# A change to a kernel

A Trainium2 kernel in raw Bass. Each change is traced through the code before it is run; then its result is given, and at the end why.

## The inputs

From the reference program:

~~~python
kernel_name = 'mk_decoder_postln_d1_seqx_r8_bb5d4b'
~~~

The reference program's inputs, by name, type and shape:

~~~text
x: float32 [32, 64, 512]
ctx_4096: float32 [32, 64, 512]
L0_attn_Win: float32 [64, 512]
L0_attn_bin: float32 [64]
L0_attn_ln1_w: float32 [4, 64]
L0_attn_ln1_b: float32 [4, 64]
L0_attn_phz_re: float32 [4, 64]
L0_attn_phz_im: float32 [4, 64]
L0_attn_lc_re: float32 [4, 64]
L0_attn_lc_im: float32 [4, 64]
L0_attn_sc_lin: float32 [4, 64]
L0_attn_ln2_w: float32 [4, 64]
L0_attn_ln2_b: float32 [4, 64]
L0_attn_W1: float32 [4, 256, 64]
L0_attn_b1: float32 [4, 256]
L0_attn_W2: float32 [4, 64, 256]
L0_attn_b2: float32 [4, 64]
L0_attn_lnl_w: float32 [64]
L0_attn_lnl_b: float32 [64]
L0_attn_Wout: float32 [512, 64]
L0_attn_bout: float32 [512]
L0_ffn_weight: float32 [512, 512]
L0_ffn_bias: float32 [512]
~~~

## The kernel

This version passes the check below. Parts that the changes do not touch are left out, as marked.

~~~python
from contextlib import ExitStack
import concourse.bass as bass
import numpy as np
from concourse import mybir
ALU = mybir.AluOpType
ACT = mybir.ActivationFunctionType
AX_X = mybir.AxisListType.X
F32 = mybir.dt.float32
BF16 = mybir.dt.bfloat16
I32 = mybir.dt.int32
P = 128
NB = 32
L = 64
V = 512
D = 64
F = 256
DEPTH = 4
EPS = 1e-5
ROWS = NB * L
PAIRS = ROWS // P
LAST = PAIRS - 1
# ... lines 22 to 24 left out
N = 512
VC = V // P
BLK = 32
NBLK = V // BLK
TOP = 8
NG = VC * 2
SETS = 4
WROW = PAIRS - VC
MAGIC = 1.5 * 2.0 ** 22
# ... lines 34 to 38 left out
def correlation_matrices():
# ... lines 40 to 49 left out
    last = np.eye(L)[L - 1:]
    y, x, corr, back = forms(2 * np.pi * np.arange(1, 32) / L)
    cy = np.concatenate([y, one, alt, last])
    xq = np.concatenate([x, one, alt, zero])
# ... lines 54 to 59 left out
    on = nback / 2
    def both(c, of=(0, 1)):
        m = np.zeros((P, P))
        for s in of:
# ... lines 64 to 75 left out
    mats = [both(ctx, (0,)), both(ctx, (1,)), diagonal(ny[HEAD:]), both(xq),
# ... lines 77 to 88 left out
CTX_RING = 4
SLOTS = 2 * DEPTH
LANE_BANK = (6, 7, 5, 4)
def context_lanes():
    lanes, used = {}, [0] * len(LANE_BANK)
    for t in range(PAIRS):
# ... lines 95 to 99 left out
class Chain:
    def __init__(self, eng, sem):
        self.eng, self.sem, self.n = eng, sem, 0
    def __call__(self, ins):
        ins.then_inc(self.sem, 1)
        self.n += 1
        return self.n
    def wait(self, mark):
        self.eng.wait_ge(self.sem, mark)
    def then_wait(self, ins):
        self.wait(self(ins))
def build(nc, xT, x, ctx_in, consts_in, winT, w1T, w2T, woutT, cols, wq_in, rows, out):
    with ExitStack() as stack:
        def sb(name, shape, dt=F32):
            return stack.enter_context(nc.sbuf_tensor(name, shape, dt))
        def sem(name):
            return stack.enter_context(nc.semaphore(name))
        ps = stack.enter_context(nc.psum_tensor("ps", [P, 8 * N], F32))
        def bank(b):
            return ps[:, b * N:(b + 1) * N]
        ctxf = sb("ctxf", [P, PAIRS * 3 * N])
        X = sb("X", [P, PAIRS * N])
        big = sb("big", [P, 16 * N])
        H = sb("H", [P, HC])
        consts = sb("consts", [P, NMAT * P])
        ident_bf = sb("ident_bf", [P, P], BF16)
        ctx_ring = sb("ctx_ring", [P, CTX_RING * N])
        win_sb = sb("win_sb", [P, VC * D])
        w1d = sb("w1d", [P, DEPTH * F])
        w2_all = sb("w2_all", [P, DEPTH * 2 * D])
        woz = sb("woz", [P, 2 * V])
        ones = sb("ones", [SPLIT, P], BF16)
        wqT = sb("wqT", [P, VC * V], BF16)
        rows_sb = sb("rows_sb", [P, 2 * V])
        raw = sb("raw", [P, NCOLS])
        tab = sb("tab", [P, DEPTH * T_LEN])
        bc = sb("bc", [P, 1 + 8 + VC])
        base = sb("base", [P, DEPTH + 1])
        sm = sb("sm", [P, 24 * DEPTH])
        eps = sb("eps", [P, 1])
        lnv = sb("lnv", [P, 3 * SETS * 8])
        m8 = sb("m8", [P, 2 * NG * TOP])
        e8 = sb("e8", [P, NG * TOP])
        w8 = sb("w8", [P, NG * TOP])
        den = sb("den", [P, 3 * NG])
        qs = sb("qs", [P, 2 * 2 * NBLK])
# ... lines 146 to 152 stand in the diff
        hid = [piece(k) for k in (3, 11, 12, 13)]
        hid_last = [piece(4 + q) for q in range(4)]
        U1, U2 = piece(6), piece(7)
        SQ_LAST, RS_LAST = piece(13), piece(6)
        SQ, RS, XN = ([piece(k), piece(8 + k)] for k in range(3))
        VB, MB = piece(14), piece(15)
        HB = [bank(b) for b in (4, 2, 0, 5)]
        HB_LAST = [bank(b) for b in (2, 4, 7, 3)]
        XC = [bank(3), bank(1)]
        PQ = piece(0, 2)
        CR = [piece(2 + k) for k in range(2)]
        REST, G, PART, WN, WT = (piece(4 + k) for k in range(5))
        part = ctxf[0:SPLIT, (3 * PAIRS - 2) * N:(3 * PAIRS - 1) * N].bitcast(BF16)
        bias3 = win_sb[0:SPLIT, :].bitcast(BF16)
        PW = [piece(9 + k) for k in range(3)]
        JUNK = [piece(12), piece(13), PART]
        def mat(k):
            return consts[:, k * P:(k + 1) * P]
        s_cols, s_consts, s_mats, s_win_in, s_w2_in, s_wout_in, s_rows, s_x, s_xlate, s_wq_in = (
            sem(n) for n in ("s_cols", "s_consts", "s_mats", "s_win_in", "s_w2_in", "s_wout_in", "s_rows", "s_x",
                             "s_xlate", "s_wq_in"))
        s_w1 = [sem(f"s_w1_{k}") for k in range(DEPTH)]
        s_cform = [sem(f"s_cform{k}") for k in range(len(LANE_BANK))]
        s_fe = [sem(f"s_fe{k}") for k in range(len(LANE_BANK))]
        s_xt = [sem(f"s_xt{k}") for k in range(4)]
        s_ctx = [sem(f"s_ctx{k}") for k in range(CTX_RING)]
        s_dve, s_actc, s_pool = sem("s_dve"), sem("s_actc"), sem("s_pool")
        (s_zero, s_eps, s_mag, s_tanh, s_winc, s_bc, s_idb, s_winmm, s_b1, s_base, s_b1sum, s_w1s, s_sq1, s_var1, s_rs1, s_xn1, s_silu, s_scan,
         s_xc, s_sq2, s_var2, s_rs2, s_xn2, s_w2c, s_hidmm, s_act, s_mlp, s_hn) = (
            sem(n) for n in ("s_zero", "s_eps", "s_mag", "s_tanh", "s_winc", "s_bc", "s_idb", "s_winmm", "s_b1",
                             "s_base", "s_b1sum", "s_w1s", "s_sq1", "s_var1", "s_rs1", "s_xn1", "s_silu", "s_scan", "s_xc", "s_sq2", "s_var2",
                             "s_rs2", "s_xn2", "s_w2c", "s_hidmm", "s_act", "s_mlp", "s_hn"))
        s_amax, s_scaled, s_magic, s_qd, s_qt, s_qe = (
            [sem(f"{n}_{k}") for k in "wx"]
            for n in ("s_amax", "s_scaled", "s_magic", "s_qd", "s_qt", "s_qe"))
        (s_xb, s_xblate, s_y, s_q, s_pq, s_c, s_ce, s_m8, s_d8, s_e8, s_den, s_l8, s_gs, s_g, s_mr, s_wn, s_wt, s_wte,
         s_w, s_pw, s_o, s_bias, s_f, s_r2, s_out, s_store, s_brow) = (
# ... lines 190 to 195 stand in the diff
            return t[bass.ts(k + g * (PAIRS // 2), P), :]
        def row(n):
            return X[:, bass.ts(n, N)]
        def column(l, k):
            at = l * T_LEN + T_VEC + k
            return tab[:, at:at + 1]
        def context_copied(eng, copy, t, f):
            lane, before = LANES[t, f]
            eng.wait_ge(s_cform[lane], before + 1)
            copy(ctxf[:, (3 * t + f) * N:(3 * t + f + 1) * N], bank(LANE_BANK[lane])).then_inc(s_fe[lane], 1)
        def stats(k, n):
            return lnv[:, (SETS * k + n % SETS) * 8:(SETS * k + n % SETS + 1) * 8]
        def here(n):
            return 0 <= n < PAIRS
        block = stack.enter_context(nc.Block())
        @block.sync
        def _(sp):
            sp.dma_start(raw[:, :], cols).then_inc(s_cols, 16)
            sp.dma_start(win_sb[:, :].rearrange("p (c d) -> p c d", c=VC),
                         winT.rearrange("(c p) d -> p c d", p=P)).then_inc(s_win_in, 16)
            sp.dma_start(consts[:, IDENT * P:], consts_in[:, IDENT * P:]).then_inc(s_mats, 16)
            sp.dma_start(rows_sb[0:SPLIT, V:2 * V], rows[V:2 * V].partition_broadcast(SPLIT)).then_inc(s_brow, 16)
            for cc in range(2):
                for g in range(2):
                    k = 2 * cc + g
                    sp.dma_start(piece(4 * k, 4).rearrange("p (c r) -> p c r", c=VC),
                                 xT.rearrange("(c p) r -> p c r", p=P)[:, :, g * HC + cc * N:g * HC + (cc + 1) * N]
                                 ).then_inc(s_xt[k], 16)
            sp.dma_start(consts[:, 0:IDENT * P], consts_in[:, 0:IDENT * P]).then_inc(s_consts, 16)
            for r in range(2):
                sp.dma_start(ctx_ring[:, r * N:(r + 1) * N], pair_rows(ctx_in, r // 2, r % 2)).then_inc(s_ctx[r], 16)
            sp.dma_start(w2_all[:, :].rearrange("p (l d) -> p l d", d=D),
                         w2T.rearrange("(l p) d -> p l d", p=P)).then_inc(s_w2_in, 16)
            def layer_weights(l):
                for g in range(2):
                    sp.dma_start(w1d[g * D:(g + 1) * D, l * F:(l + 1) * F],
                                 w1T[bass.ts(l, D), :]).then_inc(s_w1[l], 16)
            for l in range(DEPTH):
                layer_weights(l)
            sp.dma_start(X[:, WROW * N:].rearrange("p (t k) -> p t k", t=VC),
                         wq_in.rearrange("(t p) k -> p t k", p=P)).then_inc(s_wq_in, 16)
            for r in range(2, 4):
                sp.dma_start(ctx_ring[:, r * N:(r + 1) * N], pair_rows(ctx_in, r // 2, r % 2)).then_inc(s_ctx[r], 16)
            sp.wait_ge(s_zero, 1)
            for g in range(2):
                sp.dma_start(woz[g * D:(g + 1) * D, g * V:(g + 1) * V], woutT).then_inc(s_wout_in, 16)
            sp.dma_start(rows_sb[:, 0:V], rows[0:V].partition_broadcast(P)).then_inc(s_rows, 16)
            def load_x(k0, k1, s):
                for g in range(2):
                    sp.dma_start(X[:, :].rearrange("p (k g c) -> p k g c", g=2, c=V)[:, k0:k1, g, :],
                                 x[g * HC + k0 * P:g * HC + k1 * P, :].rearrange("(k p) c -> p k c", p=P)
                                 ).then_inc(s, 16)
            load_x(0, WROW // 2, s_x)
            def context_rows(t):
                for f in range(3):
                    lane, before = LANES[t - CTX_RING, f]
                    sp.wait_ge(s_cform[lane], before + 1)
                r = t % CTX_RING
                sp.dma_start(ctx_ring[:, r * N:(r + 1) * N], pair_rows(ctx_in, t // 2, t % 2)).then_inc(s_ctx[r], 16)
            for t in range(CTX_RING, PAIRS):
# ... lines 256 to 264 stand in the diff
            mm = nc.tensor.matmul
            pe.wait_ge(s_mats, 16)
            pe.wait_ge(s_cols, 16)
            mm(bank(2)[:, 0:DEPTH], mat(CENTER), raw[:, B2 * DEPTH:(B2 + 1) * DEPTH], start=True, stop=True)
            mm(bank(2)[:, DEPTH:DEPTH + 1], mat(CENTER), raw[:, BIN:BIN + 1], start=True, stop=True,
               ).then_inc(s_bc, 1)
            pe.wait_ge(s_winc, 1)
            for cc in range(2):
                for g in range(2):
                    pe.wait_ge(s_xt[2 * cc + g], 16)
                for c in range(VC):
                    if cc == 1 and c == 2:
                        pe.wait_ge(s_sq1, 1)
                        mm(bank(0), mat(MEAN), SQ[0], start=True, stop=True).then_inc(s_var1, 1)
                    for g in range(2):
                        last = mm(XC[cc][g * D:(g + 1) * D, :], win_sb[:, c * D:(c + 1) * D],
                                  piece(4 * (2 * cc + g) + c), start=(c == 0), stop=(c == VC - 1),
                                  skip_group_check=True)
                last.then_inc(s_winmm, 1)
            def context_form(t, f):
# ... lines 285 to 289 left out
                mm(bank(LANE_BANK[lane]), mat((CY_0, CY_1, CY_C)[f])[half, :], ctx_ring[half, r * N:(r + 1) * N],
# ... lines 291 to 300 left out
            def projection(n):
                if here(n):
                    pe.wait_ge(s_hn, 1 if n < PAIRS // 2 else 2)
                    if n == 0:
                        pe.wait_ge(s_wout_in, 32)
                    if n >= 1:
                        pe.wait_ge(s_sum[0], n)
                    mm(bank(0), H[:, n // 2 * P:(n // 2 + 1) * P], woz[:, n % 2 * V:(n % 2 + 1) * V],
                       start=True, stop=True).then_inc(s_y, 1)
            def query_forms(n):
                if here(n):
                    pe.wait_ge(s_ln[0], n + 1)
                    for b in range(2):
                        if n >= 3:
                            pe.wait_ge(s_pw, 3 * n - 7 + b)
                        elif n >= 1:
                            pe.wait_ge(s_pq, 2 * n - 1 + b)
                        half = slice(b * L, (b + 1) * L)
                        mm(bank(5 + b)[0:EVEN, :], mat(XQ_A)[half, 0:EVEN], row(n)[half, :], start=True, stop=True
                           ).then_inc(s_q, 1)
            def correlation(n):
                if here(n):
                    pe.wait_ge(s_pq, 2 * n + 2)
                    if n == 0:
                        pe.wait_ge(s_act, 4 * SLOTS)
                    if n >= 1:
                        pe.wait_ge(s_ce, n)
                    for j in range(VC):
                        for b in range(2):
                            last = mm(ps[:, 2 * N + j * P + b * L:2 * N + j * P + (b + 1) * L],
                                      PQ[0:EVEN, b * N + j * P:b * N + (j + 1) * P], mat(IC_E)[0:EVEN, 0:L],
                                      start=True, stop=True)
                    last.then_inc(s_c, 1)
            def weights_to_time(n):
                if here(n):
# ... lines 336 to 344 stand in the diff
                                                   WN[:, j * P:(j + 1) * P], mat(IDENT))
                    last.then_inc(s_wt, 1)
            def weight_rest_forms(n):
                if here(n):
                    pe.wait_ge(s_wte, n + 1)
                    if n == 0:
                        pe.wait_ge(s_act, 4 * SLOTS)
                    if n >= 1:
                        pe.wait_ge(s_pw, 3 * n - 2)
                    mm(bank(7), mat(XW_C), WT, start=True, stop=True).then_inc(s_w, 1)
            def weight_forms(n):
                if here(n):
                    for b in range(2):
                        pe.wait_ge(s_pq, min(2 * n + 5 + b, 2 * PAIRS))
                        half = slice(b * L, (b + 1) * L)
                        mm(bank(5 + b), mat(XW_A)[half, :], WT[half, :], start=True, stop=True).then_inc(s_w, 1)
            def out_rest(n):
                if here(n):
                    pe.wait_ge(s_pw, 3 * n + 1)
                    if n == 0:
                        pe.wait_ge(s_rs1, SLOTS + 2)
                    if n >= 1:
                        pe.wait_ge(s_sum[1], n)
                        pe.wait_ge(s_amax[1], n)
                    mm(bank(4), mat(OI_C), PW[0], start=True, stop=False, skip_group_check=True)
            def out_even(n):
                if here(n):
                    for b in range(2):
                        pe.wait_ge(s_pw, 3 * n + 2 + b)
# ... lines 374 to 389 stand in the diff
                        pe.wait_ge(s_qe[0], VC)
# ... lines 391 to 400 stand in the diff
                for j in range(k):
                    mm(bank(0), ident_bf[:, :], wqT[:, j % VC * V:(j % VC + 1) * V], start=True, stop=True)
            def mixed(m):
                o, l = 1 - m % 2, (m - 1) // 2
                hs = hid_last if m == SLOTS else hid
                for j in range(2):
# ... lines 407 to 413 stand in the diff
                last.then_inc(s_mlp, 1)
            def slot(m):
                s, o, l = m % 2, 1 - m % 2, (m - 1) // 2
                first, second, early = m < SLOTS, m >= 1, m == SLOTS
                hb = HB_LAST if early else HB
                if second:
                    pe.wait_ge(s_sq1, m + 1)
                    mm(bank(0), mat(MEAN), SQ[s], start=True, stop=True).then_inc(s_var1, 1)
                    pe.wait_ge(s_scan, m)
                    mm(XC[o], mat(CENTER), U1, start=False, stop=False, skip_group_check=True).then_inc(s_xc, 1)
                    context_rest(2 * m - 1)
                    if m == 1:
                        pe.wait_ge(s_b1sum, 1)
                    pe.wait_ge(s_sq2, m)
                    mm(bank(2), mat(MEAN), SQ[o], start=True, stop=True).then_inc(s_var2, 1)
                if m == 0:
# ... lines 430 to 433 left out
                if m == 0:
                    pe.wait_ge(s_base, 1)
                    for k in range(DEPTH):
                        pe.wait_ge(s_w1[k], 32)
                        for j in range(2):
                            at = 8 + 2 * k + j
                            last = mm(bank(2)[:, at:at + 1], w1d[0:D, k * F + j * P:k * F + (j + 1) * P],
                                      raw[0:D, LN2_B * DEPTH + k:LN2_B * DEPTH + k + 1], start=True, stop=True)
                    last.then_inc(s_b1, 1)
# ... lines 443 to 446 left out
                if second:
                    pe.wait_ge(s_w1s, l + 1)
                    pe.wait_ge(s_xn2, m)
                    for j in range(2):
                        for g in range(2):
# ... lines 452 to 454 left out
                            mm(hb[2 * j + g], w1d[g * D:(g + 1) * D, l * F + j * P:l * F + (j + 1) * P],
# ... lines 456 to 459 left out
                    context_pair(2 * m + 1)
                if second and not early:
                    if m == 1:
                        pe.wait_ge(s_w2c, 1)
                    mixed(m)
            for m in range(SLOTS + 1):
                slot(m)
            for t in range(1, PAIRS + 11):
                weights_to_time(t - 7)
                out_even(t - 8)
                weight_rest_forms(t - 7)
                weight_forms(t - 7)
                feed_forward(t - 10)
                if t == LAST + 7:
                    pe.wait_ge(s_sum[0], PAIRS)
                if LAST + 7 <= t < LAST + 10:
# ... lines 476 to 482 stand in the diff
                    pe.wait_ge(s_sq1, SLOTS + 2)
                    mm(bank(4), mat(MEAN), SQ_LAST, start=True, stop=True).then_inc(s_var1, 1)
                quantized_to_channels(t - 9)
                if LAST + 7 <= t < LAST + 10:
                    kept_busy(DRAIN_BUSY[t - LAST - 7][1])
                out_rest(t - 7)
                projection(t)
                if t == 2:
                    mixed(SLOTS)
        @block.scalar
        def _(act):
            a = nc.scalar.activation
            nc.scalar.preload_act_table_set("silu_and_others")
            act.wait_ge(s_mag, 1)
            a(sm[:, 4 * DEPTH:5 * DEPTH], sm[:, 3 * DEPTH:4 * DEPTH], ACT.Sqrt).then_inc(s_tanh, 1)
            act.wait_ge(s_mag, 2)
# ... lines 499 to 502 left out
            def copy(to, of):
                return a(to, of, ACT.Copy)
            squared, scaled_by = {}, {}
            def squares(k, n):
                if here(n):
                    st = stats(k, n)
                    act.wait_ge(s_sum[k], n + 1)
                    if n:
                        chain.wait(squared[k, n - 1])
                    squared[k, n] = chain(a(JUNK[k], row(n), ACT.Square, bias=st[:, 0:1], scale=-float(V),
                                         accum_out=st[:, 2:3]))
                    chain(nc.scalar.mul(st[:, 1:2], st[:, 0:1], -1.0 / V))
            def inverse_root(k, n):
                st = stats(k, n)
                chain.wait(squared[k, n])
                chain.then_wait(a(st[:, 3:4], st[:, 2:3], ACT.Ln, bias=eps[:, :], scale=1.0 / V ** 3))
                return a(st[:, 4:5], st[:, 3:4], ACT.Exp, scale=-0.5)
            def factors(k, n):
                if here(n):
                    st = stats(k, n)
                    chain.then_wait(inverse_root(k, n))
                    scaled_by[k, n] = chain(a(st[:, 5:6], st[:, 1:2], ACT.Copy, scale=st[:, 4:5]))
            def last_factors(n):
                if here(n):
                    inverse_root(2, n).then_inc(s_r2, 1)
            def normalise(k, n):
                if here(n):
                    st = stats(k, n)
                    chain.wait(scaled_by[k, n])
                    a(row(n), row(n), ACT.Identity, bias=st[:, 5:6], scale=st[:, 4:5]).then_inc(s_ln[k], 1)
            def corr_out(n):
                if here(n):
# ... lines 535 to 538 left out
                    a(CR[n % 2], bank(2), ACT.Copy).then_inc(s_ce, 1)
            def top_exponentials(n):
                if here(n):
                    act.wait_ge(s_d8, n + 1)
                    a(e8[:, :], e8[:, :], ACT.Exp).then_inc(s_e8, 1)
            def log_sum(n):
                if here(n):
                    act.wait_ge(s_den, n + 1)
                    if n >= 1:
                        act.wait_ge(s_gs, n)
                    a(den[:, NG:2 * NG], den[:, 0:NG], ACT.Ln).then_inc(s_l8, 1)
            def probabilities(n):
                if here(n):
                    act.wait_ge(s_gs, n + 1)
                    a(w8[:, :], w8[:, :], ACT.Exp).then_inc(s_g, 1)
                    a(G, G, ACT.Exp).then_inc(s_g, 1)
            def weights_out(n):
                if here(n):
                    act.wait_ge(s_wt, n + 1)
                    if n >= 1:
# ... lines 559 to 569 stand in the diff
                hb, hs = (HB_LAST, hid_last) if early else (HB, hid)
                if m < 2:
                    act.wait_ge(s_base, 1)
                    act.wait_ge(s_winmm, m + 1)
                else:
                    act.wait_ge(s_base, 2)
                    act.wait_ge(s_mlp, m - 1)
                a(SQ[s], XC[s], ACT.Square, bias=base[:, m // 2:m // 2 + 1]).then_inc(s_sq1, 1)
                if second:
                    context_copied(act, copy, 2 * m - 1, 0)
                act.wait_ge(s_var1, m + 1)
                chain.then_wait(a(RS[s], bank(0), ACT.Ln, bias=eps[:, :]))
                a(RS[s], RS[s], ACT.Exp, scale=-0.5).then_inc(s_rs1, 1)
                if second:
                    act.wait_ge(s_xc, m)
                    a(SQ[o], XC[o], ACT.Square, bias=base[:, l:l + 1]).then_inc(s_sq2, 1)
                    context_copied(act, copy, 2 * m - 1, 2)
                    act.wait_ge(s_var2, m)
                    chain.then_wait(a(RS[o], bank(2), ACT.Ln, bias=eps[:, :]))
# ... lines 589 to 606 left out
            def weight_channels(l):
                act.wait_ge(s_qt[0], l + 1)
                a(wqT[:, :].rearrange("p (c n) -> p c n", c=VC)[:, :, bass.ts(l, P)],
                  bank(4 if l == VC - 1 else 2).bitcast(BF16)[:, 0:V].rearrange("p (c n) -> p c n", c=VC), ACT.Copy).then_inc(s_qe[0], 1)
            for m in range(SLOTS + 1):
                slot(m)
            for t in range(PAIRS + 10):
                squares(0, t)
                corr_out(t - 3)
                if t == 3:
                    weight_channels(VC - 1)
# ... lines 618 to 631 left out
                if t == 4:
                    act.wait_ge(s_var1, SLOTS + 2)
                    chain.then_wait(a(RS_LAST, bank(4), ACT.Ln, bias=eps[:, :]))
                    a(RS_LAST, RS_LAST, ACT.Exp, scale=-0.5).then_inc(s_rs1, 1)
                probabilities(t - 3)
        @block.gpsimd
        def _(pool):
            g_ = nc.gpsimd
            chain = Chain(pool, s_pool)
            g_.memset(woz[:, :], 0.0).then_inc(s_zero, 1)
            g_.memset(ones[:, :], 1.0)
            chain.then_wait(g_.memset(ends[:, :].bitcast(F32), 2.0 ** 127))
            def blocks(ap):
                return ap.rearrange("p (b k) -> p b k", k=BLK)
            def scaled(which, src, par, count):
                pool.wait_ge(s_amax[which], count)
                top = qs[:, 2 * par * NBLK:(2 * par + 1) * NBLK]
                inverse = qs[:, (2 * par + 1) * NBLK:(2 * par + 2) * NBLK]
# ... lines 650 to 657 stand in the diff
                             rows_sb[:, 0:V].unsqueeze(1).broadcast_to([P, n1 - n0, V]), accum_op=ALU.add
                             ).then_inc(s, 16)
            def weights_rounded(l):
                chain.wait(weight_sum[l])
# ... lines 662 to 668 stand in the diff
                pool.wait_ge(s_xn1, m + 1)
                if m % 2 == 0:
                    if l >= 1:
                        weights_rounded(l - 1)
                        pool.wait_ge(s_qd[0], l)
                    scaled(0, row(WROW + l), l % 2, l + 1)
                else:
                    pool.wait_ge(s_magic[0], l + 1)
                    chain.then_wait(g_.tensor_scalar(VB, VB, 1.5, -1.5, ALU.min, ALU.max))
                    weight_sum[l] = chain(g_.tensor_tensor(VB, VB, MB, ALU.add))
            pool.wait_ge(s_base, 1)
            for l in range(DEPTH):
                add = g_.tensor_tensor(base[:, l + 1:l + 2], base[:, l:l + 1], column(l, B2), ALU.add)
                if l < DEPTH - 1:
                    chain.then_wait(add)
                else:
# ... lines 685 to 687 left out
            for l in range(DEPTH):
                g_.tensor_scalar(w1d[:, l * F:(l + 1) * F], w1d[:, l * F:(l + 1) * F],
# ... lines 690 to 696 left out
            pool.wait_ge(s_hn, 1)
            weights_rounded(VC - 1)
            pool.wait_ge(s_xlate, 32)
            add_bout(WROW, PAIRS, s_xblate)
# ... lines 701 to 704 left out
            def top_differences(n):
                if here(n):
# ... lines 707 to 709 left out
                    top = tops(n)
                    g_.tensor_tensor(groups(e8[:, :], TOP), top, top[:, :, 0:1].broadcast_to([P, NG, TOP]),
                                     ALU.subtract).then_inc(s_d8, 1)
            def differences(n):
                if here(n):
# ... lines 715 to 719 left out
                    top, sh = tops(n), den[:, 2 * NG:3 * NG].unsqueeze(2)
                    chain.then_wait(g_.tensor_tensor(sh, top[:, :, 0:1], den[:, NG:2 * NG].unsqueeze(2), ALU.add))
                    chain(g_.tensor_tensor(groups(w8[:, :], TOP), top, sh.broadcast_to([P, NG, TOP]), ALU.subtract))
                    g_.tensor_tensor(groups(G, L), groups(CR[n % 2], L), sh.broadcast_to([P, NG, L]),
                                     ALU.subtract).then_inc(s_gs, 1)
            def chosen(n):
                if here(n) and n < LAST:
                    pool.wait_ge(s_mr, n + 1)
                    if n >= 1:
                        pool.wait_ge(s_wt, n)
                    g_.tensor_tensor(WN, G, REST, ALU.subtract).then_inc(s_wn, 1)
            def clamped(n):
                if here(n) and n < LAST:
                    pool.wait_ge(s_magic[1], n + 1)
                    chain.then_wait(g_.tensor_scalar(VB, VB, 1.5, -1.5, ALU.min, ALU.max))
                    return chain(g_.tensor_tensor(VB, VB, MB, ALU.add))
            def rounded_off(n, mark):
# ... lines 737 to 745 stand in the diff
                    pool.wait_ge(s_r2, n + 1)
                    g_.tensor_scalar(row(n), row(n), st[:, 1:2], st[:, 4:5], ALU.add, ALU.mult).then_inc(s_out, 1)
            def block_scaled(n):
                if here(n) and n < LAST:
                    if n == 0:
                        pool.wait_ge(s_qd[0], VC)
                    else:
                        pool.wait_ge(s_qd[1], n)
                    scaled(1, row(n), n % 2, n + 1)
            for t in range(PAIRS + 8):
                block_scaled(t - 3)
                chosen(t - 1)
                top_differences(t)
                finished(t - 7)
                mark = clamped(t - 3)
                differences(t)
                rounded_off(t - 3, mark)
        @block.vector
        def _(dve):
            v_ = nc.vector
            tt, ts, stt = v_.tensor_tensor, v_.tensor_scalar, v_.scalar_tensor_tensor
# ... lines 767 to 776 left out
            def col(ap):
                return ap.unsqueeze(2)
# ... lines 779 to 782 left out
            do(ts(s_(2), s_(0), 0.0, None, ALU.is_equal))
            tt(s_(3), s_(0), s_(2), ALU.add).then_inc(s_mag, 1)
            dve.wait_ge(s_win_in, 16)
            wv = win_sb[:, :].rearrange("p (c d) -> p c d", c=VC)
            do(v_.tensor_reduce(bc[:, 9:9 + VC], wv, AX_X, ALU.add))
            do(ts(bc[:, 9:9 + VC], bc[:, 9:9 + VC], 1.0 / D, None, ALU.mult))
            tt(wv, wv, bc[:, 9:9 + VC].unsqueeze(2).broadcast_to([P, VC, D]), ALU.subtract).then_inc(s_winc, 1)
# ... lines 790 to 793 left out
            do(ts(s_(6), s_(6), 0.5, None, ALU.mult))
            ch(v_.reciprocal(s_(7), s_(6)))
            ch(tt(s_(8), vec(PHZ_RE), s_(2), ALU.add))
            do(ts(s_(11), s_(2), -1.0, 1.0, ALU.mult, ALU.add))
# ... lines 798 to 805 left out
            while m < L:
# ... lines 807 to 811 left out
                cm, nm = (col(s_(k)).broadcast_to([P, DEPTH, m]) for k in (12, 13))
# ... lines 813 to 821 left out
            scl = col(vec(SCL)).broadcast_to([P, DEPTH, L])
# ... lines 823 to 829 left out
            do(v_.tensor_copy(tb(T_R, L), col(s_(16)).broadcast_to([P, DEPTH, L])))
# ... lines 831 to 837 left out
            ch(v_.tensor_copy(tb(T_VEC + B2), col(bank(2)[:, 0:DEPTH])))
            ch.wait(ch.n)
            v_.tensor_copy(base[:, 0:1], bank(2)[:, DEPTH:DEPTH + 1]).then_inc(s_base, 1)
# ... lines 841 to 844 left out
            bias, b0, b1 = rows_sb[0:SPLIT, V:2 * V], part[:, 0:V], part[:, V:2 * V]
# ... lines 846 to 849 left out
            ch(ts(b0, b0, one_of(0), None, ALU.mult))
            ch(ts(b1, b1, one_of(1), None, ALU.mult))
            do(ts(bias, bias, one_of(2), None, ALU.mult))
            do(tt(b0, b0, b1, ALU.add))
            def bias_rows():
                dve.wait_ge(s_winmm, 2)
                tt(bias3[:, :], b0, bias, ALU.add).then_inc(s_bias, 1)
                v_.tensor_copy(ident_bf[:, :], mat(IDENT)).then_inc(s_idb, 1)
            def centred_weights():
# ... lines 859 to 861 left out
                do(ts(bc[:, 1:9], bc[:, 1:9], 1.0 / D, None, ALU.mult))
                tt(w2v, w2v, bc[:, 1:9].unsqueeze(2).broadcast_to([P, 8, D]), ALU.subtract).then_inc(s_w2c, 1)
            def blocks(ap):
                return ap.rearrange("p (b k) -> p b k", k=BLK)
            def scales(which, src, par, most):
                do(v_.tensor_reduce(most, blocks(src), AX_X, ALU.max, apply_absolute_value=True))
                ts(qs[:, 2 * par * NBLK:(2 * par + 1) * NBLK].bitcast(I32), most.bitcast(I32), 0x7F800000, None,
                   ALU.bitwise_and).then_inc(s_amax[which], 1)
            def magic(which, count):
                dve.wait_ge(s_scaled[which], count)
                do(ts(MB.bitcast(I32).rearrange("p (b k) -> p k b", k=BLK), VB.bitcast(I32).rearrange("p (b k) -> p k b", k=BLK),
                      0x7F800000, None, ALU.bitwise_and))
                ts(MB, MB, 0.25, MAGIC, ALU.max, ALU.mult).then_inc(s_magic[which], 1)
            def seqs(ap):
                return ap.rearrange("p (s t) -> p s t", t=L)
            def table(l, at):
                at += l * T_LEN
                return tab[:, at:at + L].unsqueeze(1).broadcast_to([P, SEQ // 2, L])
            def tables(l, at, n):
                at += l * T_LEN
                return (tab[:, at:at + 2 * n].rearrange("p (v t) -> p v t", v=2).unsqueeze(2)
                        .broadcast_to([P, 2, SEQ // 2, n]))
            VS, US = (piece(k, 2).rearrange("p (v s t) -> p v s t", v=2, t=L) for k in (4, 6))
            def residual(k, m, b):
                st = stats(k, m)
                stt(row(m), bank(b), 0.0, row(m), ALU.add, ALU.add, accum_out=st[:, 0:1]).then_inc(s_sum[k], 1)
            def attended(n):
                if here(n):
# ... lines 890 to 894 left out
            def crossed(n):
                if here(n):
# ... lines 897 to 900 left out
            def fed(n):
                if here(n):
                    dve.wait_ge(s_f, n + 1)
                    if n >= SETS:
                        dve.wait_ge(s_out, n - SETS + 1)
                    residual(2, n, 1)
            def query_products(n):
                if here(n):
                    for b in range(2):
# ... lines 910 to 912 left out
                        at = (3 * n + b) * N
                        tt(PQ[0:EVEN, b * N:(b + 1) * N], bank(5 + b)[0:EVEN, :], ctxf[0:EVEN, at:at + N], ALU.mult
                           ).then_inc(s_pq, 1)
            def largest(n):
                if here(n):
# ... lines 918 to 920 left out
                    top = m8[:, n % 2 * NG * TOP:(n % 2 + 1) * NG * TOP]
                    for g in range(NG):
                        last = v_.max(top[:, g * TOP:(g + 1) * TOP], CR[n % 2][:, g * L:(g + 1) * L])
                    last.then_inc(s_m8, 1)
            def top_sum(n):
                if here(n):
# ... lines 927 to 931 left out
            def without_largest(n):
                if here(n):
# ... lines 934 to 936 left out
                    for g in range(NG):
                        last = v_.match_replace(REST[:, g * L:(g + 1) * L], w8[:, g * TOP:(g + 1) * TOP],
                                                G[:, g * L:(g + 1) * L], 0.0)
                    last.then_inc(s_mr, 1)
            def weight_products(n):
                if here(n):
                    for b, (to, chunk) in enumerate(((7, 2), (5, 0), (6, 1))):
                        dve.wait_ge(s_w, 3 * n + b + 1)
                        if n >= 1:
                            dve.wait_ge(s_o, n)
                        at = (3 * n + chunk) * N
                        tt(PW[b], bank(to), ctxf[:, at:at + N], ALU.mult).then_inc(s_pw, 1)
            def block_scales(n):
                if here(n):
                    dve.wait_ge(s_ln[1], n + 1)
                    if n >= 2:
                        dve.wait_ge(s_qd[1], n - 1)
                    dve.wait_ge(s_sum[1], n + 1)
# ... lines 955 to 961 stand in the diff
                    dve.wait_ge(s_wt, n)
                    tt(WN, G, REST, ALU.subtract).then_inc(s_wn, 1)
            def last_quantized(n):
                if n == LAST:
                    vb, mb = H[:, 0:N], H[:, N:2 * N]
                    top, inverse = (qs[:, (2 * (n % 2) + k) * NBLK:(2 * (n % 2) + k + 1) * NBLK] for k in range(2))
                    dve.wait_ge(s_amax[1], n + 1)
                    do(tt(inverse.bitcast(I32), ends[:, :], top.bitcast(I32), ALU.subtract))
                    do(tt(blocks(vb), blocks(row(n)), inverse.unsqueeze(2).broadcast_to([P, NBLK, BLK]), ALU.mult))
                    do(ts(mb.bitcast(I32), vb.bitcast(I32), 0x7F800000, None, ALU.bitwise_and))
                    ch(ts(mb, mb, 0.25, MAGIC, ALU.max, ALU.mult))
# ... lines 973 to 980 stand in the diff
                dve.wait_ge(s_rs1, SLOTS + s + 1)
                do(stt(h, XC[s], base[:, DEPTH:DEPTH + 1], rs, ALU.add, ALU.mult))
                ts(h, h, raw[:, LNL_W:LNL_W + 1], raw[:, LNL_B:LNL_B + 1], ALU.mult, ALU.add).then_inc(s_hn, 1)
            def slot(m):
                s, o, l, lo = m % 2, 1 - m % 2, m // 2, (m - 1) // 2
                first, second, early = m < SLOTS, m >= 1, m == SLOTS
                rf = RS[s]
                if second:
                    context_copied(dve, v_.tensor_copy, 2 * m - 2, 1)
                if m == 1:
                    dve.wait_ge(s_b1, 1)
                    tt(tb(T_VEC + B1_0, 2), tb(T_VEC + B1_0, 2), bank(2)[:, 8:8 + 2 * DEPTH]
                       .rearrange("p (l j) -> p l j", j=2), ALU.add).then_inc(s_b1sum, 1)
                if first:
                    dve.wait_ge(s_base, 1 if m < 2 else 2)
                    dve.wait_ge(s_rs1, m + 1)
                    stt(XN[s], XC[s], base[:, l:l + 1], RS[s], ALU.add, ALU.mult).then_inc(s_xn1, 1)
# ... lines 998 to 1003 left out
                elif first and s == 0:
                    scales(0, row(WROW + l), l % 2, qa[:, :])
                elif first:
                    magic(0, l + 1)
# ... lines 1008 to 1011 left out
                if first and second:
                    context_copied(dve, v_.tensor_copy, 2 * m, 2)
                    context_copied(dve, v_.tensor_copy, 2 * m, 0)
                if first:
                    dve.wait_ge(s_silu, m + 1)
                    do(tt(VS, seqs(SQ[s]).unsqueeze(1).broadcast_to([P, 2, SEQ // 2, L]), tables(l, T_COS, L),
                          ALU.mult))
                    do(tt(VS[:, :, :, 0:1], VS[:, :, :, 0:1], tables(l, T_INIT, 1), ALU.add))
                    u1 = ch(v_.tensor_tensor_scan(U1, rf, piece(4), 0.0, ALU.mult, ALU.add))
                    u2 = ch(v_.tensor_tensor_scan(U2, rf, piece(5), 0.0, ALU.mult, ALU.add))
                    ch.wait(u1)
                    ch.wait(u2)
                    do(tt(US, US, tables(l, T_COSG, L), ALU.mult))
                    tt(U1, U1, U2, ALU.add).then_inc(s_scan, 1)
                if m == 0:
                    dve.wait_ge(s_wq_in, 16)
                    scales(0, row(WROW), 0, qa[:, :])
# ... lines 1029 to 1042 stand in the diff
                largest(t - 4)
                if t == 6:
                    last_norm(1, RS_LAST)
                rounding(t - 7)
                top_sum(t - 4)
                query_products(t - 3)
                crossed(t - 6)
def kernel(**inputs):
    import numpy as _np
    import concourse.bacc as _bacc
    from concourse import mybir as _mybir
    from concourse.bass_utils import run_bass_kernel_spmd as _run
    v = {k: _np.asarray(a) for k, a in inputs.items()}
    flat = v["x"].reshape(ROWS, V)
    def by_channel(name):
        a = v["L0_attn_" + name]
        return _np.tile(a.reshape(-1, D).T, (2, 1))
# ... lines 1060 to 1063 left out
    arrays = {
        "xT": flat.T,
        "x": flat,
        "ctx": v["ctx_4096"].reshape(ROWS, V),
# ... lines 1068 to 1080 left out
    out = nc.dram_tensor("out_0_dram", (ROWS, V), F32, kind="ExternalOutput").ap()
    build(nc, *args, out)
    r = _run(nc, [arrays], core_ids=[0])
    return r.results[0]["out_0_dram"].reshape(NB, L, V)
~~~

## The check

Each version is built for the chip and then run in the instruction-level simulator with its race detector on. The run must end, and the outputs must be finite and agree with the reference within bounds. A version can fail by a data race, a semaphore race, a deadlock, NaN or inf, wrong values, a read of memory that it has not written, or a refusal by the build. The simulator fills memory that was never written with NaN and refuses most reads of bytes that still belong to an earlier tile.

## Change 1, to the kernel above

~~~diff
--- before.py
+++ after.py
@@ -146,7 +146,8 @@
         qa = sb("qa", [P, NBLK])
         ends = sb("ends", [P, NBLK], I32)
         xq = sb("xq", [P, V], BF16)
-        xqT = ctx_ring[:, 0:N // 2].bitcast(BF16)
+        xqT = [ctx_ring[:, k * (N // 2):(k + 1) * (N // 2)].bitcast(BF16) for k in range(2)]
+        XQ = [xq[:, :], ctx_ring[:, N:N + N // 2].bitcast(BF16)]
         pw = ctxf[:, (3 * PAIRS - 1) * N:3 * PAIRS * N]
         def piece(k, n=1):
             return big[:, k * N:(k + n) * N]
@@ -190,6 +191,7 @@
             sem(n) for n in ("s_xb", "s_xblate", "s_y", "s_q", "s_pq", "s_c", "s_ce", "s_m8", "s_d8", "s_e8", "s_den",
                              "s_l8", "s_gs", "s_g", "s_mr", "s_wn", "s_wt", "s_wte", "s_w", "s_pw", "s_o", "s_bias",
                              "s_f", "s_r2", "s_out", "s_store", "s_brow"))
+        s_xqt = [sem(f"s_xqt{k}") for k in range(2)]
         s_sum = [sem(f"s_sum{k}") for k in range(3)]
         s_ln = [sem(f"s_ln{k}") for k in range(2)]
         def pair_rows(t, k, g):
@@ -256,9 +258,19 @@
                 context_rows(t)
             sp.wait_ge(s_scaled[0], VC)
             load_x(WROW // 2, PAIRS // 2, s_xlate)
-            for n in range(PAIRS):
-                sp.wait_ge(s_out, n + 1)
-                sp.dma_start(pair_rows(out, n // 2, n % 2), row(n)).then_inc(s_store, 16)
+            def quantized_to_channels(n):
+                if n < LAST:
+                    sp.wait_ge(s_qd[1], n + 1)
+                    if n >= 2:
+                        sp.wait_ge(s_f, n - 1)
+                    sp.dma_start_transpose(xqT[n % 2].rearrange('p (c t) -> p c t', c=VC), XQ[n % 2]).then_inc(s_xqt[n % 2], 16)
+            def stored(n):
+                if here(n):
+                    sp.wait_ge(s_out, n + 1)
+                    sp.dma_start(pair_rows(out, n // 2, n % 2), row(n)).then_inc(s_store, 16)
+            for n in range(PAIRS + 3):
+                quantized_to_channels(n)
+                stored(n - 3)
             sp.wait_ge(s_store, 16 * PAIRS)
         @block.tensor
         def _(pe):
@@ -336,9 +348,7 @@
                     pe.wait_ge(s_wn, n + 1)
                     if n == 0:
                         pe.wait_ge(s_act, 4 * SLOTS)
-                    if n >= 3:
-                        pe.wait_ge(s_qe[1], n - 2)
-                    elif n >= 1:
+                    if n >= 1:
                         pe.wait_ge(s_wte, n)
                     for j in range(VC):
                         last = nc.tensor.transpose(ps[:, 3 * N + j * P:3 * N + (j + 1) * P],
@@ -374,16 +384,16 @@
                         last = mm(bank(4)[b * L:(b + 1) * L, :], mat(OI_A)[:, 0:L], PW[1 + b], start=False,
                                   stop=True, skip_group_check=True)
                     last.then_inc(s_o, 1)
-            def transposes(which, count, to):
+            def transposes(which, count, to, of):
                 pe.wait_ge(s_qd[which], count)
                 dst = to.bitcast(BF16)
                 for c in range(VC):
-                    last = nc.tensor.transpose(dst[:, c * P:(c + 1) * P], xq[:, c * P:(c + 1) * P], ident_bf[:, :])
+                    last = nc.tensor.transpose(dst[:, c * P:(c + 1) * P], of[:, c * P:(c + 1) * P], ident_bf[:, :])
                 last.then_inc(s_qt[which], 1)
             def quantized_to_channels(n):
-                if here(n):
-                    pe.wait_ge(s_wte, min(n + 3, PAIRS))
-                    transposes(1, n + 1, bank(3))
+                if n == LAST:
+                    pe.wait_ge(s_wte, PAIRS)
+                    transposes(1, n + 1, bank(3), XQ[n % 2])
             def feed_forward(n):
                 if here(n):
                     if n == 0:
@@ -391,10 +401,14 @@
                         pe.wait_ge(s_bias, 1)
                     if n >= 1:
                         pe.wait_ge(s_sum[2], n)
+                    pe.wait_ge(s_magic[1], min(n + 2, LAST))
                     mm(bank(1), ones[:, :], bias3[:, :], start=True, stop=False)
-                    pe.wait_ge(s_qe[1], n + 1)
+                    if n < LAST:
+                        pe.wait_ge(s_xqt[n % 2], 16 * (n // 2 + 1))
+                    else:
+                        pe.wait_ge(s_qe[1], 1)
                     for c in range(VC):
-                        last = mm(bank(1), xqT[:, c * P:(c + 1) * P], wqT[:, c * V:(c + 1) * V],
+                        last = mm(bank(1), xqT[n % 2][:, c * P:(c + 1) * P], wqT[:, c * V:(c + 1) * V],
                                   start=False, stop=(c == VC - 1))
                     last.then_inc(s_f, 1)
             def kept_busy(k):
@@ -407,7 +421,7 @@
                     pe.wait_ge(s_act, 4 * m - 2 + 2 * j)
                     if j == 1 and m in (3, 5, 7):
                         pe.wait_ge(s_idb, 1)
-                        transposes(0, l, bank(2))
+                        transposes(0, l, bank(2), XQ[0])
                     for g in range(2):
                         last = mm(XC[o][g * D:(g + 1) * D, :], w2_all[:, (2 * l + j) * D:(2 * l + j + 1) * D],
                                   hs[2 * j + g], start=False, stop=(j == 1), skip_group_check=True)
@@ -476,7 +490,7 @@
                     kept_busy(DRAIN_BUSY[t - LAST - 7][0])
                 correlation(t - 5)
                 if t == 5:
-                    transposes(0, VC, bank(4))
+                    transposes(0, VC, bank(4), XQ[0])
                 query_forms(t - 4)
                 if t == 5:
                     pe.wait_ge(s_qe[0], VC)
@@ -559,11 +573,10 @@
                         act.wait_ge(s_w, 3 * n)
                     a(WT, bank(3), ACT.Copy).then_inc(s_wte, 1)
             def quantized_out(n):
-                if here(n):
-                    act.wait_ge(s_qt[1], n + 1)
-                    if n >= 1:
-                        act.wait_ge(s_f, n)
-                    a(xqT, bank(3).bitcast(BF16)[:, 0:V], ACT.Copy).then_inc(s_qe[1], 1)
+                if n == LAST:
+                    act.wait_ge(s_qt[1], 1)
+                    act.wait_ge(s_f, n - 1)
+                    a(xqT[n % 2], bank(3).bitcast(BF16)[:, 0:V], ACT.Copy).then_inc(s_qe[1], 1)
             def slot(m):
                 s, o, l = m % 2, 1 - m % 2, (m - 1) // 2
                 first, second, early = m < SLOTS, m >= 1, m == SLOTS
@@ -650,8 +663,8 @@
                 chain.then_wait(g_.tensor_tensor(inverse.bitcast(I32), ends[:, :], top.bitcast(I32), ALU.subtract))
                 g_.tensor_tensor(blocks(VB), blocks(src), qs[:, (2 * par + 1) * NBLK:(2 * par + 2) * NBLK]
                                  .unsqueeze(2).broadcast_to([P, NBLK, BLK]), ALU.mult).then_inc(s_scaled[which], 1)
-            def dequantize(which, par):
-                g_.tensor_tensor(blocks(xq[:, :]), blocks(VB), qs[:, 2 * par * NBLK:(2 * par + 1) * NBLK].unsqueeze(2)
+            def dequantize(which, par, to):
+                g_.tensor_tensor(blocks(to), blocks(VB), qs[:, 2 * par * NBLK:(2 * par + 1) * NBLK].unsqueeze(2)
                                  .broadcast_to([P, NBLK, BLK]), ALU.mult).then_inc(s_qd[which], 1)
             def add_bout(n0, n1, s):
                 g_.dma_start(X[:, n0 * N:n1 * N].rearrange("p (n c) -> p n c", c=V),
@@ -662,7 +675,7 @@
                 chain.then_wait(g_.tensor_tensor(VB, VB, MB, ALU.subtract))
                 if l >= 1:
                     pool.wait_ge(s_qt[0], l)
-                dequantize(0, l % 2)
+                dequantize(0, l % 2, XQ[0])
             weight_sum = [0] * VC
             def slot(m):
                 l = m // 2
@@ -737,9 +750,9 @@
                 if here(n) and n < LAST:
                     chain.wait(mark)
                     chain.then_wait(g_.tensor_tensor(VB, VB, MB, ALU.subtract))
-                    if n >= 1:
-                        pool.wait_ge(s_qt[1], n)
-                    dequantize(1, n % 2)
+                    if n >= 2:
+                        pool.wait_ge(s_xqt[n % 2], 16 * (n // 2))
+                    dequantize(1, n % 2, XQ[n % 2])
             def finished(n):
                 if here(n):
                     st = stats(2, n)
@@ -955,7 +968,13 @@
                     scales(1, row(n), n % 2, bank(4)[:, 0:NBLK])
             def rounding(n):
                 if here(n) and n < LAST:
-                    magic(1, n + 1)
+                    dve.wait_ge(s_scaled[1], n + 1)
+                    if n == 0:
+                        dve.wait_ge(s_hn, 2)
+                    if n >= 2:
+                        dve.wait_ge(s_sum[2], n - 1)
+                    do(ts(bank(1).bitcast(I32), VB.bitcast(I32), 0x7F800000, None, ALU.bitwise_and))
+                    ts(MB, bank(1), 0.25, MAGIC, ALU.max, ALU.mult).then_inc(s_magic[1], 1)
             def last_chosen(n):
                 if n == LAST:
                     dve.wait_ge(s_mr, n + 1)
@@ -973,8 +992,8 @@
                     do(ts(vb, vb, 1.5, -1.5, ALU.min, ALU.max))
                     do(tt(vb, vb, mb, ALU.add))
                     do(tt(vb, vb, mb, ALU.subtract))
-                    dve.wait_ge(s_qt[1], n)
-                    tt(blocks(xq[:, :]), blocks(vb), top.unsqueeze(2).broadcast_to([P, NBLK, BLK]), ALU.mult
+                    dve.wait_ge(s_xqt[n % 2], 16 * (n // 2))
+                    tt(blocks(XQ[n % 2]), blocks(vb), top.unsqueeze(2).broadcast_to([P, NBLK, BLK]), ALU.mult
                        ).then_inc(s_qd[1], 1)
             def last_norm(s, rs):
                 h = H[:, s * N:(s + 1) * N]
@@ -1029,14 +1048,11 @@
                     centred_weights()
             for m in range(SLOTS + 1):
                 slot(m)
-            for t in range(PAIRS + 11):
-                if t != LAST + 8:
-                    fed(t - 10)
+            for t in range(PAIRS + 9):
                 attended(t)
                 weight_products(t - 6)
                 block_scales(t - 7)
-                if t == LAST + 7:
-                    fed(LAST - 2)
+                fed(t - 9)
                 last_quantized(t - 7)
                 without_largest(t - 5)
                 last_chosen(t - 5)
~~~

### Trace

1. The hunks in order.
- Buffers: `xqT` becomes two 256-column pieces of `ctx_ring` (0:256 and 256:512, viewed as bf16). `XQ` is `xq` plus `ctx_ring[:, 512:768]`.
- Semaphores: `s_xqt[0..1]` are new.
- SP: a transposing DMA for n < 15, interleaved with the output stores, which lag by 3.
- PE `weights_to_time`: the `s_qe[1]` wait goes and `s_wte` >= n serves every n >= 1.
- PE `transposes` takes a source; `quantized_to_channels` runs only for n = 15.
- PE `feed_forward` adds `s_magic[1]`, and waits on `s_xqt` or on `s_qe[1]` >= 1. The two weight calls pass `XQ[0]`.
- ACT `quantized_out`: only n = 15, with `s_qt[1]` >= 1 and `s_f` >= 14.
- Pool `dequantize` takes a target; `rounded_off` waits on `s_xqt`.
- DVE `rounding` goes through bank 1. `last_quantized` waits on `s_xqt` in place of `s_qt[1]` and writes `XQ[1]`. The loop is 25 trips with `fed(t - 9)`.

2. Ring space: `ctx_ring` has 2048 fp32 columns, so all pieces fit and are disjoint. Slots 0 and 1 last hold t = 12 and 13. Can pool's first write to `XQ[1]` meet PE's late read of slot 1? `rounded_off(1)` follows `s_amax[1]`, from `block_scales(1)`, which waits `s_ln[1]` and `s_sum[1]` for pair 1. That pair passed through PE matmuls issued after the front end's slots. The Trainium skill says MATMULs complete in program order, so slot 1 was finished. The same chain covers the first DMA into slot 0. Closed.

3. **Transposing DMA**: SP is an HWDGE issuer, the dtype is bf16, there are 128 partitions and the destination is SBUF; these meet what the Trainium skill asks for on issuer, dtype, partitions and destination, and it also asks for 32-byte alignment. Piece starts at 0, 1024 and 2048 bytes within the ring keep alignment if the ring starts aligned. The output view is [128, 4, 128] and the source [128, 512], so block c should receive columns c*128 onward transposed, as the PE version did. All transposes come from one issuer, so the two-stream corruption does not arise. No printed line refuses it.

4. `s_xqt` counts. DMA n adds 16 to `s_xqt[n % 2]`. `feed_forward(0)` waits 16 on [0]; n = 7 waits 64 on [1], met by DMAs 1, 3, 5, 7; n = 14 waits 128 on [0], met by 0, 2, ..., 14. Can DMAs n and n + 2 be in flight together and mix their partial counts? DMA n + 2 waits `s_f` >= n + 1, so `feed_forward(n)` is done, and that waited for DMA n. Closed; the same wait protects `xqT[n % 2]`.

5. `XQ` reuse by pool: `rounded_off(n)` waits 16*(n // 2). For n = 2 that is DMA 0, for n = 14 it is 112 = DMAs 0 to 12 even. Each old content has been read. For n = 0, `XQ[0]` was last read by `transposes(0, VC, ...)` at PE t = 5, before PE work for pair 0's output, so pool comes after. Closed.

6. Bank 1 between DVE and PE. `rounding(n)` writes bank 1 as int32 (a legal 4-byte PSUM write) and reads it as one PSUM input. Pair 0 waits `s_hn` >= 2, after `last_norm(1, ...)` has read XC[1] = bank 1. `feed_forward(0)` waits `s_magic[1]` >= 2, so `rounding(0)` and `rounding(1)` are over. `rounding(2)` waits `s_sum[2]` >= 1, that is `fed(0)`. In the middle, `feed_forward(7)` waits 9 and `rounding(9)` waits `s_sum[2]` >= 8. At the end `feed_forward(14)` and (15) wait 15, all that exist. PE and DVE alternate. Closed.

7. Deadlock. DVE trip t runs `fed(t - 9)`, needing PE trip t + 1's `feed_forward(t - 9)`. That needs `rounding(t - 8)`, trip t - 1. Before it on PE stand `weights_to_time(t - 6)` (needs `without_largest(t - 6)`, trip t - 1), `out_even(t - 7)` (`weight_products(t - 7)`, trip t - 1) and `weight_forms(t - 6)` (`query_products(t - 4)`, trip t - 1). `rounding(t - 7)` needs `fed(t - 9)`, earlier in the same trip. On SP, DMA n stands behind `stored(n - 4)`, which needs `finished(n - 4)`; pool runs that in trip n + 3, before `rounded_off(n)`. No cycle appears in the printed lines.

8. Bank 3: `weights_to_time(n)` waits `s_wte` >= n, so ACT has read the earlier result. The sole quantized transpose into bank 3 waits `s_wte` >= 16. ACT writes `xqT[1]` after `s_f` >= 14, so `feed_forward(13)`, its last reader, is done; `feed_forward(15)` waits `s_qe[1]` >= 1. Closed.

9. `s_qd[1]` has two incrementers: pool `dequantize(1, ...)` for n = 0..14 (15 increments) and DVE in `last_quantized(15)` (`.then_inc(s_qd[1], 1)`). Is DVE's increment always the sixteenth? The old line `dve.wait_ge(s_qt[1], n)` with n = 15 meant that PE had transposed pairs 0..14, and each such transpose followed `s_qd[1]` >= n + 1. So pool's fifteen came first.

The new line is `dve.wait_ge(s_xqt[n % 2], 16 * (n // 2))` = `s_xqt[1]` >= 112, met by odd DMAs 1..13. DMA 13 waited `s_qd[1]` >= 14. Nothing there concerns pair 14, which uses `s_xqt[0]`.

10. Other orderings on DVE trip 22, before that increment: `block_scales(15)` waits `s_qd[1]` >= n - 1 = 14 only, `s_ln[1]` >= 16 and `s_sum[1]` >= 16. `fed(13)` waits `s_f` >= 14, so `feed_forward(13)`, needing `s_magic[1]` >= 15 and DMA 13; and `s_out` >= 10, so `finished(9)` in pool trip 16. Pool's `rounded_off(14)` stands in trip 17. `s_magic[1]` = 15 only lets pool start `clamped(14)`; its completion is not waited for. `s_amax[1]` >= 16 is DVE's own. The body of `last_quantized` is printed in full and contains no further wait.

11. Consequence: with pool at 14, DVE's increment makes `s_qd[1]` 15. SP's `sp.wait_ge(s_qd[1], n + 1)` for n = 14 waits for 15, so either increment can meet it. If DVE's does, DMA 14 would read `XQ[0]` while pool still writes pair 14. Both tiles are distinct, so `XQ[1]` itself is safe; PE's wait for 16 needs both increments and is sound.

12. Weighing. Addresses, bank 1 handoff, `s_xqt` counts and progress all close. The one fault is the lost order between pool's fifteenth and DVE's increment of `s_qd[1]`. It holds whatever the timing, since no wait links them, so a detector of semaphore races should report it. A data race on `XQ[0]` would only follow from it. The forecast is a semaphore race at the drain, on SP's wait for 15.

Verdict before the run: it fails with a semaphore race (chance of passing: 10 in 100).

### Result

The version failed with a semaphore race.

~~~text
SemaphoreRace: DVE (I-4209) increments semaphore 168:s_qd_x from 15 to 16 and is not ordered after SP (I-195)'s wait for it >= 15, which can be met by Pool (I-2863) (incremented it to 15) and also by this update: on hardware the wait may pass after either.
~~~

## Trying a fix

Steps 9 to 11 found this fault: I-4209 is the increment in `last_quantized(15)`, I-2863 is `rounded_off(14)`'s dequantization, and I-195 is SP's wait for 15 before DMA 14. DVE must again wait for Pool's fifteen increments of `s_qd[1]` before it adds its own.

~~~diff
--- before.py
+++ after.py
@@ -994,4 +994,5 @@
                     do(tt(vb, vb, mb, ALU.subtract))
                     dve.wait_ge(s_xqt[n % 2], 16 * (n // 2))
+                    dve.wait_ge(s_qd[1], n)
                     tt(blocks(XQ[n % 2]), blocks(vb), top.unsqueeze(2).broadcast_to([P, NBLK, BLK]), ALU.mult
                        ).then_inc(s_qd[1], 1)
~~~

With n = 15, DVE's increment follows Pool's fifteenth, which is the one SP's wait counts. Pool needs `s_amax[1]` and `s_magic[1]` at 15, both from DVE trip 21, DMA 12, and `finished(10)` behind `fed(10)` of trip 19, so the wait in trip 22 closes no cycle in the printed lines. What remains is a fault that the race hid, chiefly wrong values from the transposing DMA's layout. Chance of passing: 85 in 100.

The patched version passed the check.

The pass confirms that DVE's increment now follows Pool's fifteenth, that the new wait closes no cycle, and that the transposing DMA gives values within the bounds; the patched version was not run on a chip. It cures the fault. It gives up the overlap of DVE's last product with Pool's work on pair 14. "DVE must again wait" is too strong: a semaphore of its own for that increment, awaited by PE, would also serve.

## Why change 1 failed

The deciding rule is that of a wait for at least a count: an increment outside that count is safe when it is ordered after the wait, or after the increments that the wait counted. DVE's update was ordered after neither.

Before the change, `dve.wait_ge(s_qt[1], n)` protected it, since PE's fifteenth set of transposes itself followed Pool's fifteenth increment.

A chip could be harmed: the Trainium skill says engines synchronise only through semaphores, so with DVE first, DMA 14 could read `XQ[0]` before Pool has written it (not run).

The trace in hindsight. The forecast was right, and by the right cause: steps 9 to 11 hold. Recounted: 16 * 7 = 112 from DMAs 1, 3, ..., 13; `s_out` >= 13 - 4 + 1 = 10; Pool's `rounded_off(14)` in trip 17.

Step 3 left open whether the build takes the transposing DMA. The patched version keeps that line, so the build accepts it and the simulated values agree; this says nothing about a chip. The same pass fits the closures of steps 6 and 7, as the bank 1 handoff and the loop order are unchanged there.

To carry over. When a wait is replaced by one on a semaphore split by parity, check which items the old wait covered, especially the other-parity item just before the last. If two engines increment one semaphore, find each wait whose count leaves one of the increments out, and check that this increment comes after the wait or after the increments that the wait counts. A wait that needs all of them, as PE's wait for 16 does, asks for no order between them.
